# Causal attention plus routed-LoRA gate: a hand-synchronised five-engine pipeline driven by one static job plan, with hi/lo float32r matmuls

A Trainium2 kernel in raw Bass, reviewed for correctness before it was run.

## The reference

~~~python
import numpy as np
import jax
import jax.numpy as jnp
def _softmax(x, axis=-1):
    return jax.nn.softmax(x, axis=axis)
def _gelu(x):
    return jax.nn.gelu(x, approximate=True)
def _silu(x):
    return jax.nn.silu(x)
def _sigmoid(x):
    return jax.nn.sigmoid(x)
def _layernorm(x, axis=-1, eps=1e-05):
    m = jnp.mean(x, axis=axis, keepdims=True)
    v = jnp.var(x, axis=axis, keepdims=True)
    return (x - m) / jnp.sqrt(v + eps)
def _scatter_add(tgt, idx, src, axis=0):
    return tgt.at[idx].add(src)
def _segment_sum(src, seg, n):
    return jax.ops.segment_sum(src, seg, n)
kernel_name = 'mk_recurrent_d1_jaxref_r8_f07194'
def setup_inputs(seed: int=0):
    np.random.seed(seed)
    _w = jnp.asarray
    def _L0_attn_setup():
        import jax, jax.numpy as jnp
        import numpy as np
        key = jax.random.key(seed)
        ks = jax.random.split(key, 5)
        B, S, D = (1, 512, 256)
        H, Dh = (16, 128)
        scale = 1.0 / np.sqrt(D).astype(np.float32)
        return {'x': jax.random.normal(ks[0], (B, S, D), dtype=jnp.float32), 'W_K': jax.random.normal(ks[1], (H, Dh, D), dtype=jnp.float32) * scale, 'W_Q': jax.random.normal(ks[2], (H, Dh, D), dtype=jnp.float32) * scale, 'W_V': jax.random.normal(ks[3], (H, Dh, D), dtype=jnp.float32) * scale, 'W_O': jax.random.normal(ks[4], (D, H * Dh), dtype=jnp.float32) * scale}
    _L0_attn_in = _L0_attn_setup()
    def _L0_ffn_setup():
        import jax, jax.numpy as jnp
        import numpy as np
        B_, S, D = (4, 512, 256)
        OUT = 256
        E, R = (8, 16)
        ALPHA = 32.0
        SCALING = ALPHA / R
        key = jax.random.key(seed)
        ks = jax.random.split(key, 6)
        x = jax.random.normal(ks[0], (B_, S, D), dtype=jnp.float32)
        W_base = jax.random.normal(ks[1], (OUT, D), dtype=jnp.float32) * D ** (-0.5)
        b_base = jax.random.normal(ks[2], (OUT,), dtype=jnp.float32) * 0.01
        router_W = jax.random.normal(ks[3], (E, D), dtype=jnp.float32) * D ** (-0.5)
        A = jax.random.normal(ks[4], (E, R, D), dtype=jnp.float32) * D ** (-0.5)
        Bw = jax.random.normal(ks[5], (E, OUT, R), dtype=jnp.float32) * 0.02
        return {'x': x, 'W_base': W_base, 'b_base': b_base, 'router_W': router_W, 'A': A, 'Bw': Bw}
    _L0_ffn_in = _L0_ffn_setup()
    _d = {'L0_attn_x': _L0_attn_in['x'], 'L0_attn_W_K': _L0_attn_in['W_K'], 'L0_attn_W_Q': _L0_attn_in['W_Q'], 'L0_attn_W_V': _L0_attn_in['W_V'], 'L0_attn_W_O': _L0_attn_in['W_O'], 'L0_ffn_W_base': _L0_ffn_in['W_base'], 'L0_ffn_b_base': _L0_ffn_in['b_base'], 'L0_ffn_router_W': _L0_ffn_in['router_W'], 'L0_ffn_A': _L0_ffn_in['A'], 'L0_ffn_Bw': _L0_ffn_in['Bw']}
    _x0 = _d['L0_attn_x']
    _d['L0_attn_x'] = jax.random.normal(jax.random.fold_in(jax.random.key(seed), 1), (1, 2048, 256), dtype=_x0.dtype)
    del _x0
    return _d
def reference(L0_attn_x, L0_attn_W_K, L0_attn_W_Q, L0_attn_W_V, L0_attn_W_O, L0_ffn_W_base, L0_ffn_b_base, L0_ffn_router_W, L0_ffn_A, L0_ffn_Bw):
    def _L0_attn_ref(x, W_K, W_Q, W_V, W_O):
        import jax, jax.numpy as jnp
        import numpy as np
        b, pos, d_model = x.shape
        d_head = W_K.shape[1]
        k = jnp.einsum('ihd,bpd->biph', W_K, x)
        q = jnp.einsum('ihd,bpd->biph', W_Q, x)
        v = jnp.einsum('ihd,bpd->biph', W_V, x)
        scores = jnp.einsum('biph,biqh->biqp', k, q)
        mask = jnp.tril(jnp.ones((pos, pos), dtype=x.dtype))
        masked = scores * mask - jnp.float32(10000000000.0) * (1.0 - mask)
        attn = jax.nn.softmax(masked / jnp.sqrt(jnp.float32(d_head)), axis=-1)
        z = jnp.einsum('biqp,biph->biqh', attn, v)
        z_flat = jnp.transpose(z, (0, 2, 1, 3)).reshape(b, pos, -1)
        out = jnp.einsum('df,bqf->bqd', W_O, z_flat)
        return out
    def _L0_ffn_ref(x, W_base, b_base, router_W, A, Bw):
        import jax, jax.numpy as jnp
        import numpy as np
        B_, S, D = (4, 512, 256)
        OUT = 256
        E, R = (8, 16)
        ALPHA = 32.0
        SCALING = ALPHA / R
        base_out = jnp.einsum('bsd,od->bso', x, W_base) + b_base
        logits = jnp.einsum('bsd,ed->bse', jax.lax.stop_gradient(x), router_W)
        routing_probs = jax.nn.softmax(logits, axis=-1)
        expert_idx = jnp.argmax(routing_probs, axis=-1)
        onehot = jax.nn.one_hot(expert_idx, E, dtype=x.dtype)
        h = jnp.einsum('bsd,erd->bser', x, A)
        h = h * onehot[..., None]
        delta = jnp.einsum('bser,eor->bso', h, Bw)
        return base_out + delta * SCALING
    x = L0_attn_x
    xn = _layernorm(x, axis=-1)
    s = _L0_attn_ref(xn, L0_attn_W_K, L0_attn_W_Q, L0_attn_W_V, L0_attn_W_O)
    g = _silu(_L0_ffn_ref(xn, L0_ffn_W_base, L0_ffn_b_base, L0_ffn_router_W, L0_ffn_A, L0_ffn_Bw))
    x = x + s * g
    return x
_drawn_inputs = setup_inputs
def setup_inputs(seed=0):
    import zlib
    import numpy as np
    out = dict(_drawn_inputs(seed))
    spreads = {}
    factors = {'L0_ffn_b_base': 25.325}
    for name, (base, spread) in spreads.items():
        noise = np.random.default_rng([zlib.crc32(name.encode()), seed]).standard_normal(out[name].shape)
        drawn = base * np.exp(spread * noise) if base else spread * noise
        out[name] = jnp.asarray(drawn.astype(out[name].dtype))
    for name, factor in factors.items():
        out[name] = (out[name] * factor).astype(out[name].dtype)
    return out
~~~

## The kernel

A first version; none has passed the check yet.

The kernel computes layernorm, 16-head causal attention, an expert-routed LoRA gate with SiLU and the residual add, with semaphores written by hand. PE, ScalarE, VectorE and GpSimd walk the same job list per pair of heads, so they stay in step while projections, row maxima, score tiles and value tiles interleave. The float32 operands of the `mm3` matmuls are split into float32r high and low parts and multiplied in three passes. The softmax shift and causal mask are added inside PSUM by extra matmuls, and the gate is computed after the last pair in PSUM banks 0–3.

~~~python
from collections import namedtuple
from contextlib import ExitStack
import concourse.bass as bass
from concourse import mybir
ALU = mybir.AluOpType
ACT = mybir.ActivationFunctionType
AX = mybir.AxisListType.X
F32 = mybir.dt.float32
F32R = mybir.dt.float32r
BF16 = mybir.dt.bfloat16
P = 128
TB = 4
BW = TB * P
LAG = 3
PROBS = LAG + 1
SCORE_BANKS = 3
AUX_BANKS = 3
MASKED = -1.0e10
SCALING = 2.0
EPS = 1e-5
Score = namedtuple("Score", "n head g kt")
Value = namedtuple("Value", "n head g kt")
RowMax = namedtuple("RowMax", "aux head g q c last")
Project = namedtuple("Project", "aux ev which head b")
ProjectV = namedtuple("ProjectV", "aux ev b half")
SplitZ = namedtuple("SplitZ", "gi")
Sums = namedtuple("Sums", "aux gi")
Out = namedtuple("Out", "aux gi half")
Normed = namedtuple("Normed", "aux ev c b")
def number(kinds):
    plan, aux, ev = [], 0, 0
    for kind, args in kinds:
        if kind in (Normed, Project, ProjectV):
            plan.append(kind(aux, ev, *args))
            ev += 1
        elif kind in (RowMax, Sums, Out):
            plan.append(kind(aux, *args))
        else:
            plan.append(kind(*args))
            continue
        aux += 1
    return plan, aux, ev
def row_maxes(head, g):
    jobs = [(q, c) for c in range(g + 1) for q in range(TB)]
    return [(RowMax, (head, g, q, c, k == len(jobs) - 1)) for k, (q, c) in enumerate(jobs)]
def plan_start(NB):
    kinds = [(Normed, (c, b)) for b in range(NB) for c in range(2)]
    kinds += [(Project, (w, 0, b)) for b in range(2) for w in "kq"]
    return number(kinds + row_maxes(0, 0))
def plan_pair(NB, last):
    steps = [(h, g, kt) for h in range(2) for g in range(NB) for kt in range(TB * (g + 1))]
    kinds, n, closing = [], 0, []
    for h in range(2):
        for g in range(NB):
            fill = []
            if h == 0:
                fill += [(ProjectV, (b, half)) for b in {0: (0, 1), 1: (2,), 2: (3,)}.get(g, ()) for half in range(2)]
            ahead = (h, g + 2) if g + 2 < NB else (h + 1, g + 2 - NB)
            nxt = (h, g + 1) if g + 1 < NB else (h + 1, 0)
            maxes = row_maxes(*nxt) if not (last and nxt[0] == 2) else []
            proj = [(Project, (w, *ahead)) for w in "kq"] if not (last and ahead[0] == 2) else []
            tail = []
            if h == 1 and g == NB - 1:
                tail, proj = proj, []
            half = len(maxes) // 2
            fill += maxes[:half] + proj + maxes[half:]
            count = TB * (g + 1)
            spread = count - 3 if h == 1 and g == NB - 1 else count
            done = 0
            for s in range(count):
                kinds.append((Score, (n, *steps[n])))
                if n >= LAG:
                    m = n - LAG
                    kinds.append((Value, (m, *steps[m])))
                    if closing:
                        kinds.append(closing.pop(0))
                    if m + 1 < len(steps) and steps[m + 1][:2] != steps[m][:2]:
                        gi = steps[m][0] * NB + steps[m][1]
                        kinds.append((SplitZ, (gi,)))
                        closing = [(Sums, (gi,)), (Out, (gi, 0)), (Out, (gi, 1))]
                upto = min(len(fill), -(-len(fill) * (s + 1) // spread))
                kinds += fill[done:upto]
                done = max(done, upto)
                n += 1
    for m in range(len(steps) - LAG, len(steps)):
        kinds.append((Value, (m, *steps[m])))
    gi = 2 * NB - 1
    kinds.append((SplitZ, (gi,)))
    kinds += tail[:1] + [(Sums, (gi,))] + tail[1:] + [(Out, (gi, 0)), (Out, (gi, 1))]
    return number(kinds)
def attention_layer(nc, x, wqk, wv, wo, ffn_w, lora_b, bias, out):
    S, D = x.shape[1], x.shape[2]
    DC = D // P
    NT, NB = S // P, S // BW
    H = wqk.shape[1]
    PAIRS = H // 2
    E = 8
    R = lora_b.shape[0] // E
    FW = D + E + E * R
    SCALE = float(P) ** -0.5
    assert DC == 2 and NT == TB * NB and H % 2 == 0 and E * R == P
    start_plan, START_AUX, START_EV = plan_start(NB)
    pair_plan, PAIR_AUX, PAIR_EV = plan_pair(NB, False)
    last_plan, LAST_AUX, LAST_EV = plan_pair(NB, True)
    TILES = 2 * TB * NB * (NB + 1) // 2
    GROUPS = 2 * NB
    with ExitStack() as ctx:
        def sb(name, shape, dt=F32):
            return ctx.enter_context(nc.sbuf_tensor(name, shape, dt))
        def sem(name):
            return ctx.enter_context(nc.semaphore(name))
        xT_hi, xT_lo = (sb(f"xT_{s}", [P, DC, S], F32R) for s in ("hi", "lo"))
        kT_hi, kT_lo = (sb(f"kT_{s}", [P, 6, BW], F32R) for s in ("hi", "lo"))
        qT_hi, qT_lo = (sb(f"qT_{s}", [P, NB, BW], F32R) for s in ("hi", "lo"))
        v_hi, v_lo = (sb(f"v_{s}", [P, NT, 2 * P], F32R) for s in ("hi", "lo"))
        probs = sb("probs", [P, PROBS, BW])
        p_hi, p_lo = (sb(f"p_{s}", [P, PROBS, BW], F32R) for s in ("hi", "lo"))
        z_hi, z_lo = (sb(f"z_{s}", [P, BW], F32R) for s in ("hi", "lo"))
        colsum = sb("colsum", [P, 2, BW])
        cs_hi, cs_lo = (sb(f"cs_{s}", [P, BW], F32R) for s in ("hi", "lo"))
        shift = sb("shift", [P, 2, TB, P], F32R)
        partmax = sb("partmax", [P, 2, TB, NB])
        rowmax = sb("rowmax", [P, 2, TB])
        rinv = sb("rinv", [P, 2, TB])
        acc = sb("acc", [P, NT, D])
        wraw = sb("wraw", [P, 3, BW])
        wqk_hi, wqk_lo = (sb(f"wqk_{s}", [P, 2, 2, DC, P], F32R) for s in ("hi", "lo"))
        wv_hi, wv_lo = (sb(f"wv_{s}", [P, DC, 2 * P], F32R) for s in ("hi", "lo"))
        wo_hi, wo_lo = (sb(f"wo_{s}", [P, 2, D], F32R) for s in ("hi", "lo"))
        ident = sb("ident", [P, P])
        neg_ident = sb("neg_ident", [P, P])
        ident_bf = sb("ident_bf", [P, P], BF16)
        mask_bf = sb("mask_bf", [P, P], BF16)
        mask_rows = sb("mask_rows", [P, BW])
        masked_row = sb("masked_row", [P, BW])
        zeros = sb("zeros", [P, P])
        ones = sb("ones", [P, P])
        ones_r = sb("ones_r", [P, P], F32R)
        stats = sb("stats", [P, NT, 6])
        moments = sb("moments", [P, NT, 2])
        rstd = sb("rstd", [P, 6, NT])
        rank = sb("rank", [P, TB, E])
        route = sb("route", [P, 6, TB, E])
        routed = sb("routed", [P, TB, E * R])
        rT_hi, rT_lo = (sb(f"rT_{s}", [P, TB, P], F32R) for s in ("hi", "lo"))
        gate = sb("gate", [P, 2, TB, D])
        ps = ctx.enter_context(nc.psum_tensor("ps", [P, 8, BW], F32))
        st = [ps[:, k, :] for k in range(SCORE_BANKS)]
        zb = [ps[:, SCORE_BANKS + k, :] for k in range(2)]
        aux = [ps[:, SCORE_BANKS + 2 + k, :] for k in range(AUX_BANKS)]
        x_in = [sem(f"x_in{b}") for b in range(NB)]
        wqk_in, wv_in, wo_in = sem("wqk_in"), sem("wv_in"), sem("wo_in")
        weight_hi = sem("weight_hi")
        wqk_ready, wv_ready, wo_ready = sem("wqk_ready"), sem("wv_ready"), sem("wo_ready")
        consts = sem("consts")
        made = sem("made")
        moments_done = sem("moments_done")
        sqrt_done = sem("sqrt_done")
        normed = sem("normed")
        acc_zero = sem("acc_zero")
        aux_full = sem("aux_full")
        aux_hi = sem("aux_hi")
        aux_free = sem("aux_free")
        max_ready = sem("max_ready")
        shift_ready = sem("shift_ready")
        scores_ready = sem("scores_ready")
        probs_ready = sem("probs_ready")
        hi_ready = sem("hi_ready")
        lo_ready = sem("lo_ready")
        sum_done = sem("sum_done")
        z_full = sem("z_full")
        z_hi_ready, z_lo_ready = sem("z_hi_ready"), sem("z_lo_ready")
        cs_hi_ready, cs_lo_ready = sem("cs_hi_ready"), sem("cs_lo_ready")
        rinv_ready = sem("rinv_ready")
        ffn_in = sem("ffn_in")
        ffn_w_ready = sem("ffn_w_ready")
        base_full = sem("base_full")
        routing = sem("routing")
        routed_ready = sem("routed_ready")
        routedT = sem("routedT")
        routedT_hi, routedT_lo = sem("routedT_hi"), sem("routedT_lo")
        lora_done = sem("lora_done")
        biased = sem("biased")
        gated = sem("gated")
        x_again = [sem(f"x_again{k}") for k in range(2)]
        attended = sem("attended")
        result = sem("result")
        stored = sem("stored")
        def k_slot(head, b):
            return NB + b if head % 2 and b < 2 else b
        def columns(t):
            return P * (t.kt % TB) if t.kt // TB == t.g else 0
        def tiles_until(gi):
            return sum(TB * (k % NB + 1) for k in range(gi + 1))
        def mm3(dst, w_hi, w_lo, m_hi, m_lo, first=True, last=True):
            nc.tensor.matmul(dst, w_hi, m_hi, start=first, stop=False)
            nc.tensor.matmul(dst, w_hi, m_lo, start=False, stop=False)
            return nc.tensor.matmul(dst, w_lo, m_hi, start=False, stop=last)
        def f32(ap):
            return ap.bitcast(F32)
        def evacuated(job):
            src = aux[job.aux % AUX_BANKS]
            if isinstance(job, Normed):
                cols = slice(job.b * BW, (job.b + 1) * BW)
                return src, xT_hi[:, job.c, cols], xT_lo[:, job.c, cols]
            if isinstance(job, ProjectV):
                t = TB * job.b + 2 * job.half
                return (src.rearrange("p (t n) -> p t n", t=2), v_hi[:, t:t + 2, :], v_lo[:, t:t + 2, :])
            hi, lo = (qT_hi, qT_lo) if job.which == "q" else (kT_hi, kT_lo)
            slot = job.b if job.which == "q" else k_slot(job.head, job.b)
            return src, hi[:, slot, :], lo[:, slot, :]
        block = ctx.enter_context(nc.Block())
        @block.sync
        def _(sp):
            xt = x[0].rearrange("(b t p) d -> b p t d", p=P, t=TB)
            for b in range(NB):
                sp.dma_start(acc[:, TB * b:TB * (b + 1), :], xt[b]).then_inc(x_in[b], 16)
                if b == 0:
                    sp.dma_start(wraw[:, 0, :], wqk[:, 0, :]).then_inc(wqk_in, 16)
                    sp.dma_start(wraw[:, 1, :], wv[:, 0, :]).then_inc(wv_in, 16)
                    sp.dma_start(wraw[:, 2, :], wo[:, 0, :]).then_inc(wo_in, 16)
            def loads(i, last):
                sp.wait_ge(wqk_ready, 2 * i + 1)
                sp.dma_start(wraw[:, 0, :], wqk[:, 2 * i + 1, :] if last else
                             wqk[:, bass.ds(2 * i + 1, 1), :].rearrange("p a n -> p (a n)")).then_inc(wqk_in, 16)
                if last:
                    return
                for raw, src, ready, arrived in ((1, wv, wv_ready, wv_in), (2, wo, wo_ready, wo_in)):
                    sp.wait_ge(ready, i + 1)
                    sp.dma_start(wraw[:, raw, :], src[:, bass.ds(i + 1, 1), :].rearrange("p a n -> p (a n)"))\
                      .then_inc(arrived, 16)
                sp.wait_ge(wqk_ready, 2 * i + 2)
                sp.dma_start(wraw[:, 0, :], wqk[:, bass.ds(2 * i + 2, 1), :].rearrange("p a n -> p (a n)"))\
                  .then_inc(wqk_in, 16)
            with sp.Fori(0, PAIRS - 1) as i:
                loads(i, False)
            loads(PAIRS - 1, True)
            sp.wait_ge(wqk_ready, H)
            sp.wait_ge(wv_ready, PAIRS)
            sp.wait_ge(wo_ready, PAIRS)
            for c in range(DC):
                sp.dma_start(wraw[:, c, 0:FW], ffn_w[:, c, :]).then_inc(ffn_in, 16)
            sp.dma_start(wraw[:, 2, 0:D], lora_b).then_inc(ffn_in, 16)
            sp.dma_start(wraw[:, 2, D:2 * D], bias.partition_broadcast(P)).then_inc(ffn_in, 16)
            out_t = out[0].rearrange("(b t p) d -> b p t d", p=P, t=TB)
            sp.wait_ge(lo_ready, PAIRS * TILES)
            sp.wait_ge(sum_done, PAIRS * TILES)
            for b in range(NB):
                k = b % 2
                if b >= 2:
                    sp.wait_ge(result, b - 1)
                sp.dma_start(probs[:, 2 * k:2 * k + 2, :].rearrange("p a (t d) -> p (a t) d", d=D), xt[b])\
                  .then_inc(x_again[k], 16)
                if b:
                    sp.wait_ge(result, b)
                    sp.dma_start(out_t[b - 1], acc[:, TB * (b - 1):TB * b, :]).then_inc(stored, 16)
            sp.wait_ge(result, NB)
            sp.dma_start(out_t[NB - 1], acc[:, TB * (NB - 1):, :]).then_inc(stored, 16)
            sp.wait_ge(stored, 16 * NB)
        @block.gpsimd
        def _(pool):
            splits = [0]
            def split_weights(raw, hi, lo, arrived, count, nth, ready):
                pool.wait_ge(arrived, count)
                nc.gpsimd.tensor_copy(hi, raw).then_inc(weight_hi, 1)
                pool.wait_ge(weight_hi, nth)
                nc.gpsimd.tensor_tensor(lo, raw, f32(hi), ALU.subtract).then_inc(ready, 1)
            def flat(t):
                return t.rearrange("p a b -> p (a b)") if len(t.shape) == 3 else t.rearrange("p a b c -> p (a b c)")
            nc.gpsimd.memset(ident[:, :], 0.0).then_inc(made, 1)
            nc.gpsimd.memset(neg_ident[:, :], 0.0).then_inc(made, 1)
            nc.gpsimd.memset(ident_bf[:, :], 0.0).then_inc(made, 1)
            nc.gpsimd.memset(mask_bf[:, :], 0.0).then_inc(made, 1)
            nc.gpsimd.memset(mask_rows[:, :], 0.0).then_inc(made, 1)
            nc.gpsimd.memset(zeros[:, :], 0.0)
            nc.gpsimd.memset(ones[:, :], 1.0).then_inc(made, 1)
            for e in range(E):
                nc.gpsimd.memset(rank[:, :, e:e + 1], float(E - e))
            pool.wait_ge(made, 6)
            diagonal = dict(compare_op=ALU.not_equal, base=0, pattern=[[-1, P]], channel_multiplier=1)
            nc.gpsimd.affine_select(out=ident[:, :], in_=ident[:, :], fill=1.0, **diagonal)
            nc.gpsimd.affine_select(out=neg_ident[:, :], in_=neg_ident[:, :], fill=-1.0, **diagonal)
            nc.gpsimd.affine_select(out=ident_bf[:, :], in_=ident_bf[:, :], fill=1.0, **diagonal)
            nc.gpsimd.affine_select(out=mask_bf[:, :], in_=mask_bf[:, :], compare_op=ALU.is_ge, fill=MASKED,
                                    base=0, pattern=[[1, P]], channel_multiplier=-1)
            nc.gpsimd.affine_select(out=mask_rows[:, BW - P:], in_=mask_rows[:, BW - P:], compare_op=ALU.is_ge,
                                    fill=MASKED, base=0, pattern=[[-1, P]], channel_multiplier=1)
            nc.gpsimd.tensor_copy(ones_r[:, :], ones[:, :]).then_inc(consts, 1)
            split_weights(wraw[:, 0, :], flat(wqk_hi[:, 0]), flat(wqk_lo[:, 0]), wqk_in, 16, 1, wqk_ready)
            split_weights(wraw[:, 1, :], flat(wv_hi[:, :, :]), flat(wv_lo[:, :, :]), wv_in, 16, 2, wv_ready)
            def make_shift(job, block_no):
                pool.wait_ge(max_ready, block_no)
                k = job.g % 2
                nc.gpsimd.tensor_tensor(
                    shift[:, k, :, :], neg_ident[:, None, :].broadcast_to([P, TB, P]),
                    rowmax[:, k, :][:, :, None].broadcast_to([P, TB, P]), ALU.mult).then_inc(shift_ready, 1)
            for job in start_plan:
                if isinstance(job, RowMax) and job.last:
                    pool.wait_ge(aux_full, len([j for j in start_plan if isinstance(j, Normed)]))
                    nc.gpsimd.memset(acc[:, :, :], 0.0).then_inc(acc_zero, 1)
                    make_shift(job, 1)
            def pair(i, plan, last):
                groups = 1
                for job in plan:
                    if isinstance(job, RowMax) and job.last:
                        groups += 1
                        make_shift(job, i * GROUPS + groups)
                    if not isinstance(job, Score):
                        continue
                    n, c0 = job.n, columns(job)
                    gi = job.head * NB + job.g
                    total, tile = colsum[:, gi % 2, :], probs[:, n % PROBS, :]
                    pool.wait_ge(probs_ready, i * TILES + n + 1)
                    if job.kt == 0:
                        if job.g == 0:
                            nc.gpsimd.tensor_tensor(total[:, 0:P], tile[:, 0:P], zeros[:, :], ALU.add)
                    elif job.kt == 1:
                        before = probs[:, (n - 1) % PROBS, :]
                        nc.gpsimd.tensor_tensor(total[:, c0:], before[:, c0:], tile[:, c0:], ALU.add)\
                          .then_inc(sum_done, 2)
                    else:
                        pool.wait_ge(sum_done, i * TILES + n)
                        nc.gpsimd.tensor_tensor(total[:, c0:], total[:, c0:], tile[:, c0:], ALU.add)\
                          .then_inc(sum_done, 1)
                    hi_no = 4 * i + 2
                    if n == 1:
                        split_weights(wraw[:, 2, :], flat(wo_hi[:, :, :]), flat(wo_lo[:, :, :]),
                                      wo_in, 16 * (i + 1), hi_no + 1, wo_ready)
                    if n == 6:
                        split_weights(wraw[:, 0, :], flat(wqk_hi[:, 1]), flat(wqk_lo[:, 1]),
                                      wqk_in, 16 * (2 * i + 2), hi_no + 2, wqk_ready)
                    if n == TILES // 2 + 6 and not last:
                        split_weights(wraw[:, 0, :], flat(wqk_hi[:, 0]), flat(wqk_lo[:, 0]),
                                      wqk_in, 16 * (2 * i + 3), hi_no + 3, wqk_ready)
                    if n == TILES // 2 + 14 and not last:
                        split_weights(wraw[:, 1, :], flat(wv_hi[:, :, :]), flat(wv_lo[:, :, :]),
                                      wv_in, 16 * (i + 2), hi_no + 4, wv_ready)
            with pool.Fori(0, PAIRS - 1) as i:
                pair(i, pair_plan, False)
            pair(PAIRS - 1, last_plan, True)
            hi_no = 4 * (PAIRS - 1) + 4
            for c in range(DC):
                split_weights(wraw[:, c, 0:FW], flat(wqk_hi[:, c])[:, 0:FW], flat(wqk_lo[:, c])[:, 0:FW],
                              ffn_in, 64, hi_no + c + 1, ffn_w_ready)
            split_weights(wraw[:, 2, 0:D], wv_hi[:, 0, :], wv_lo[:, 0, :], ffn_in, 64, hi_no + DC + 1, ffn_w_ready)
        @block.scalar
        def _(act):
            act.wait_ge(moments_done, 1)
            nc.scalar.activation(rstd[:, 1, :], rstd[:, 0, :], ACT.Sqrt).then_inc(sqrt_done, 1)
            def walk(plan, i, aux0, ev0):
                groups = 0
                for job in plan:
                    if isinstance(job, (Normed, Project, ProjectV)):
                        src, hi, _ = evacuated(job)
                        act.wait_ge(aux_full, aux0 + job.aux + 1)
                        nc.scalar.activation(hi, src, ACT.Copy).then_inc(aux_hi, 1)
                    elif isinstance(job, Score):
                        n, c0 = job.n, columns(job)
                        k = n % PROBS
                        act.wait_ge(scores_ready, i * TILES + n + 1)
                        if n >= PROBS:
                            act.wait_ge(sum_done, i * TILES + n - PROBS + 1)
                        src = st[n % SCORE_BANKS][:, c0:]
                        nc.scalar.activation(probs[:, k, c0:], src, ACT.Exp, scale=SCALE).then_inc(probs_ready, 1)
                        nc.scalar.activation(p_hi[:, k, c0:], src, ACT.Exp, scale=SCALE).then_inc(hi_ready, 1)
                    elif isinstance(job, SplitZ):
                        groups += 1
                        act.wait_ge(z_full, i * GROUPS + groups)
                        nc.scalar.activation(z_hi[:, :], zb[job.gi % 2], ACT.Copy).then_inc(z_hi_ready, 1)
                        act.wait_ge(sum_done, i * TILES + tiles_until(job.gi))
                        nc.scalar.activation(cs_hi[:, :], colsum[:, job.gi % 2, :], ACT.Copy)\
                          .then_inc(cs_hi_ready, 1)
            walk(start_plan, 0, 0, 0)
            with act.Fori(0, PAIRS - 1) as i:
                walk(pair_plan, i, START_AUX + i * PAIR_AUX, 0)
            walk(last_plan, PAIRS - 1, START_AUX + (PAIRS - 1) * PAIR_AUX, 0)
            for b in range(NB):
                act.wait_ge(routedT, b + 1)
                nc.scalar.activation(rT_hi[:, :, :].rearrange("p t n -> p (t n)"), aux[b % 2], ACT.Copy)\
                  .then_inc(routedT_hi, 1)
                act.wait_ge(biased, b + 1)
                g = gate[:, b % 2, :, :]
                nc.scalar.activation(g, g, ACT.Silu).then_inc(gated, 1)
        @block.vector
        def _(dve):
            for b in range(NB):
                dve.wait_ge(x_in[b], 16)
                for t in range(TB * b, TB * (b + 1)):
                    op = nc.vector.bn_stats(stats[:, t, :], acc[:, t, :])
            op.then_inc(normed, 1)
            dve.wait_ge(normed, 1)
            for t in range(NT):
                op = nc.vector.bn_aggr(moments[:, t, :], stats[:, t, :])
            op.then_inc(normed, 1)
            dve.wait_ge(normed, 2)
            nc.vector.tensor_scalar(rstd[:, 0, :], moments[:, :, 1], EPS, None, ALU.add).then_inc(moments_done, 1)
            dve.wait_ge(sqrt_done, 1)
            r, v = rstd[:, 2, :], rstd[:, 0, :]
            nc.vector.reciprocal(r, rstd[:, 1, :]).then_inc(normed, 1)
            dve.wait_ge(normed, 3)
            nc.vector.tensor_tensor(rstd[:, 3, :], r, r, ALU.mult).then_inc(normed, 1)
            dve.wait_ge(normed, 4)
            nc.vector.scalar_tensor_tensor(rstd[:, 4, :], rstd[:, 3, :], -0.5, v, ALU.mult, ALU.mult)\
              .then_inc(normed, 1)
            dve.wait_ge(normed, 5)
            nc.vector.scalar_tensor_tensor(rstd[:, 5, :], rstd[:, 4, :], 1.5, r, ALU.add, ALU.mult)\
              .then_inc(normed, 1)
            dve.wait_ge(normed, 6)
            for t in range(NT):
                nc.vector.tensor_scalar(acc[:, t, :], acc[:, t, :], moments[:, t, 0:1], rstd[:, 5, t:t + 1],
                                        ALU.subtract, ALU.mult).then_inc(normed, 1)
            dve.wait_ge(consts, 1)
            def lo_part(i, n, c0):
                k = n % PROBS
                dve.wait_ge(hi_ready, i * TILES + n + 1)
                nc.vector.tensor_tensor(p_lo[:, k, c0:], probs[:, k, c0:], f32(p_hi[:, k, c0:]), ALU.subtract)\
                  .then_inc(lo_ready, 1)
            def walk(plan, i, aux0, ev0, maxima, first_groups):
                waiting, groups = [], 0
                for job in plan:
                    if isinstance(job, (Normed, Project, ProjectV)):
                        src, hi, lo = evacuated(job)
                        dve.wait_ge(aux_hi, ev0 + job.ev + 1)
                        nc.vector.tensor_tensor(lo, src, f32(hi), ALU.subtract).then_inc(aux_free, 1)
                    elif isinstance(job, RowMax):
                        src = aux[job.aux % AUX_BANKS]
                        dst = partmax[:, job.g % 2, job.q, job.c:job.c + 1]
                        dve.wait_ge(aux_full, aux0 + job.aux + 1)
                        if job.c < job.g:
                            nc.vector.reduce_max(dst, src, axis=AX).then_inc(aux_free, 1)
                        else:
                            w = P * (job.q + 1)
                            nc.vector.tensor_tensor_reduce(
                                out=masked_row[:, 0:w], in0=src[:, 0:w], in1=mask_rows[:, BW - w:], scale=1.0,
                                scalar=-3.0e38, op0=ALU.add, op1=ALU.max, accum_out=dst).then_inc(aux_free, 1)
                        if job.last:
                            groups += 1
                            dve.wait_ge(aux_free, aux0 + job.aux + 1)
                            nc.vector.reduce_max(rowmax[:, job.g % 2, :], partmax[:, job.g % 2, :, 0:job.g + 1],
                                                 axis=AX).then_inc(max_ready, 1)
                    elif isinstance(job, Score):
                        if waiting:
                            lo_part(i, *waiting.pop(0))
                        waiting.append((job.n, columns(job)))
                    elif isinstance(job, Value):
                        while waiting and waiting[0][0] <= job.n:
                            lo_part(i, *waiting.pop(0))
                    elif isinstance(job, SplitZ):
                        done = i * GROUPS + job.gi + 1
                        dve.wait_ge(z_hi_ready, done)
                        nc.vector.tensor_tensor(z_lo[:, :], zb[job.gi % 2], f32(z_hi[:, :]), ALU.subtract)\
                          .then_inc(z_lo_ready, 1)
                        dve.wait_ge(cs_hi_ready, done)
                        nc.vector.tensor_tensor(cs_lo[:, :], colsum[:, job.gi % 2, :], f32(cs_hi[:, :]),
                                                ALU.subtract).then_inc(cs_lo_ready, 1)
                    elif isinstance(job, Sums):
                        dve.wait_ge(aux_full, aux0 + job.aux + 1)
                        src = aux[job.aux % AUX_BANKS][:, 0:2 * TB].rearrange("p (t k) -> p t k", k=2)
                        nc.vector.reciprocal(rinv[:, job.gi % 2, :], src[:, :, 0]).then_inc(aux_free, 1)
                    elif isinstance(job, Out):
                        dve.wait_ge(aux_full, aux0 + job.aux + 1)
                        if job.half == 0:
                            sums_aux = max(j.aux for j in plan if isinstance(j, Sums) and j.gi == job.gi)
                            dve.wait_ge(aux_free, aux0 + sums_aux + 1)
                        for k in range(2):
                            q = 2 * job.half + k
                            dst = acc[:, TB * (job.gi % NB) + q, :]
                            op = nc.vector.scalar_tensor_tensor(
                                dst, aux[job.aux % AUX_BANKS][:, k * D:(k + 1) * D],
                                rinv[:, job.gi % 2, q:q + 1], dst, ALU.mult, ALU.add)
                        op.then_inc(aux_free, 1)
            walk(start_plan, 0, 0, 0, 0, 0)
            dve.wait_ge(acc_zero, 1)
            with dve.Fori(0, PAIRS - 1) as i:
                walk(pair_plan, i, START_AUX + i * PAIR_AUX, START_EV + i * PAIR_EV, 1, 0)
            walk(last_plan, PAIRS - 1, START_AUX + (PAIRS - 1) * PAIR_AUX, START_EV + (PAIRS - 1) * PAIR_EV, 1, 0)
            def bcast(ap, k):
                return ap[:, :, None].broadcast_to([P, TB, k])
            for b in range(NB):
                banks = ps[:, TB * (b % 1):TB * (b % 1) + TB, :]
                dve.wait_ge(base_full, b + 1)
                logits, step = banks[:, :, D:D + E], 6 * b
                def chain(op):
                    nonlocal step
                    step += 1
                    op.then_inc(routing, 1)
                    dve.wait_ge(routing, step)
                chain(nc.vector.reduce_max(route[:, 0, :, 0], logits, axis=AX))
                chain(nc.vector.tensor_tensor(route[:, 1], logits, bcast(route[:, 0, :, 0], E), ALU.is_equal))
                chain(nc.vector.tensor_tensor(route[:, 2], route[:, 1], rank[:, :, :], ALU.mult))
                chain(nc.vector.reduce_max(route[:, 3, :, 0], route[:, 2], axis=AX))
                chain(nc.vector.tensor_tensor(route[:, 4], route[:, 2], bcast(route[:, 3, :, 0], E), ALU.is_equal))
                chain(nc.vector.tensor_scalar(route[:, 5], route[:, 4], SCALING, None, ALU.mult))
                for t in range(TB):
                    op = nc.vector.tensor_tensor(
                        routed[:, t, :].rearrange("p (e r) -> p e r", e=E),
                        banks[:, t, D + E:FW].rearrange("p (e r) -> p e r", e=E),
                        route[:, 5, t, :][:, :, None].broadcast_to([P, E, R]), ALU.mult)
                op.then_inc(routed_ready, 1)
                dve.wait_ge(routedT_hi, b + 1)
                nc.vector.tensor_tensor(rT_lo[:, :, :].rearrange("p t n -> p (t n)"), aux[b % 2],
                                        f32(rT_hi[:, :, :].rearrange("p t n -> p (t n)")), ALU.subtract)\
                  .then_inc(routedT_lo, 1)
                dve.wait_ge(lora_done, b + 1)
                g, a = gate[:, b % 2, :, :], acc[:, TB * b:TB * (b + 1), :]
                nc.vector.tensor_tensor(g, banks[:, :, 0:D],
                                        wraw[:, 2, D:2 * D][:, None, :].broadcast_to([P, TB, D]), ALU.add)\
                  .then_inc(biased, 1)
                dve.wait_ge(gated, b + 1)
                nc.vector.tensor_tensor(a, a, g, ALU.mult).then_inc(attended, 1)
                dve.wait_ge(attended, b + 1)
                dve.wait_ge(x_again[b % 2], 16 * (b // 2 + 1))
                k = b % 2
                nc.vector.tensor_tensor(a, a, probs[:, 2 * k:2 * k + 2, :].rearrange("p a (t d) -> p (a t) d", d=D),
                                        ALU.add).then_inc(result, 1)
        @block.tensor
        def _(pe):
            pe.wait_ge(consts, 1)
            def walk(plan, i, aux0, start):
                made = {}
                for job in plan:
                    if hasattr(job, "aux"):
                        dst = aux[job.aux % AUX_BANKS]
                        if not (start and job.aux < AUX_BANKS):
                            pe.wait_ge(aux_free, aux0 + max(job.aux - AUX_BANKS + 1, 0))
                    if isinstance(job, Normed):
                        for t in range(TB):
                            tok = TB * job.b + t
                            pe.wait_ge(normed, 6 + tok + 1)
                            op = nc.tensor.transpose(dst[:, t * P:(t + 1) * P],
                                                     acc[:, tok, job.c * P:(job.c + 1) * P], ident[:, :])
                        op.then_inc(aux_full, 1)
                        made["x", 0, job.b] = job.aux
                    elif isinstance(job, Project):
                        if start:
                            pe.wait_ge(wqk_ready, 1)
                            pe.wait_ge(aux_free, aux0 + made["x", 0, job.b] + 1)
                        else:
                            pe.wait_ge(wqk_ready, 2 * i + job.head + 1)
                        w, par = "qk".index(job.which), job.head % 2
                        cols = slice(job.b * BW, (job.b + 1) * BW)
                        for c in range(DC):
                            op = mm3(dst, wqk_hi[:, par, w, c, :], wqk_lo[:, par, w, c, :],
                                     xT_hi[:, c, cols], xT_lo[:, c, cols], c == 0, c == DC - 1)
                        op.then_inc(aux_full, 1)
                        made["qk", job.head, job.b] = job.aux
                    elif isinstance(job, ProjectV):
                        pe.wait_ge(wv_ready, i + 1)
                        for t in range(2):
                            tok = TB * job.b + 2 * job.half + t
                            tile = slice(tok * P, (tok + 1) * P)
                            for c in range(DC):
                                op = mm3(dst[:, t * 2 * P:(t + 1) * 2 * P], xT_hi[:, c, tile], xT_lo[:, c, tile],
                                         wv_hi[:, c, :], wv_lo[:, c, :], c == 0, c == DC - 1)
                        op.then_inc(aux_full, 1)
                        made["v", 0, job.b] = job.aux
                    elif isinstance(job, RowMax):
                        if job.q == 0 and job.c == 0:
                            at = made.get(("qk", job.head, job.g))
                            pe.wait_ge(aux_free, aux0 + (at + 1 if at is not None else 0))
                        w = P * (job.q + 1) if job.c == job.g else BW
                        nc.tensor.matmul(dst[:, 0:w], qT_hi[:, job.g, job.q * P:(job.q + 1) * P],
                                         kT_hi[:, k_slot(job.head, job.c), 0:w], start=True, stop=True)\
                          .then_inc(aux_full, 1)
                    elif isinstance(job, Score):
                        n, c0 = job.n, columns(job)
                        if job.kt == 0:
                            pe.wait_ge(shift_ready, i * GROUPS + job.head * NB + job.g + 1)
                        if n >= SCORE_BANKS:
                            pe.wait_ge(hi_ready, i * TILES + n - SCORE_BANKS + 1)
                        dst = st[n % SCORE_BANKS][:, c0:]
                        slot, tile = k_slot(job.head, job.kt // TB), slice(P * (job.kt % TB), P * (job.kt % TB + 1))
                        mm3(dst, kT_hi[:, slot, tile], kT_lo[:, slot, tile], qT_hi[:, job.g, c0:],
                            qT_lo[:, job.g, c0:], True, False)
                        if job.kt // TB == job.g:
                            nc.tensor.matmul(dst[:, 0:P], ident_bf[:, :], mask_bf[:, :], start=False, stop=False)
                        nc.tensor.matmul(dst, ones_r[:, :],
                                         shift[:, job.g % 2, :, :].rearrange("p t n -> p (t n)")[:, c0:],
                                         start=False, stop=True).then_inc(scores_ready, 1)
                    elif isinstance(job, Value):
                        n, c0 = job.n, columns(job)
                        gi, k = job.head * NB + job.g, n % PROBS
                        at = made.get(("v", 0, job.kt // TB))
                        if job.head == 0 and job.kt == TB * job.g:
                            pe.wait_ge(aux_free, aux0 + at + 1)
                        pe.wait_ge(lo_ready, i * TILES + n + 1)
                        dst = zb[gi % 2][:, c0:]
                        cols = slice(P * job.head, P * (job.head + 1))
                        op = mm3(dst, v_hi[:, job.kt, cols], v_lo[:, job.kt, cols], p_hi[:, k, c0:],
                                 p_lo[:, k, c0:], job.kt == 0, job.kt == TB * (job.g + 1) - 1)
                        if job.kt == TB * (job.g + 1) - 1:
                            op.then_inc(z_full, 1)
                    elif isinstance(job, Sums):
                        pe.wait_ge(cs_lo_ready, i * GROUPS + job.gi + 1)
                        for q in range(TB):
                            tile = slice(q * P, (q + 1) * P)
                            nc.tensor.matmul(dst[:, 2 * q:2 * q + 2], cs_hi[:, tile], ones_r[:, 0:2],
                                             start=True, stop=False)
                            op = nc.tensor.matmul(dst[:, 2 * q:2 * q + 2], cs_lo[:, tile], ones_r[:, 0:2],
                                                  start=False, stop=True)
                        op.then_inc(aux_full, 1)
                    elif isinstance(job, Out):
                        pe.wait_ge(wo_ready, i + 1)
                        pe.wait_ge(z_lo_ready, i * GROUPS + job.gi + 1)
                        for k in range(2):
                            tile = slice((2 * job.half + k) * P, (2 * job.half + k + 1) * P)
                            op = mm3(dst[:, k * D:(k + 1) * D], z_hi[:, tile], z_lo[:, tile],
                                     wo_hi[:, job.gi // NB, :], wo_lo[:, job.gi // NB, :])
                        op.then_inc(aux_full, 1)
            walk(start_plan, 0, 0, True)
            with pe.Fori(0, PAIRS - 1) as i:
                walk(pair_plan, i, START_AUX + i * PAIR_AUX, False)
            walk(last_plan, PAIRS - 1, START_AUX + (PAIRS - 1) * PAIR_AUX, False)
            pe.wait_ge(ffn_w_ready, DC + 1)
            pe.wait_ge(aux_free, START_AUX + (PAIRS - 1) * PAIR_AUX + LAST_AUX)
            for b in range(NB):
                if b:
                    pe.wait_ge(biased, b)
                for t in range(TB):
                    tok = TB * b + t
                    tile = slice(tok * P, (tok + 1) * P)
                    for c in range(DC):
                        w_hi, w_lo = (w[:, c].rearrange("p a b c -> p (a b c)")[:, 0:FW] for w in (wqk_hi, wqk_lo))
                        op = mm3(ps[:, t, 0:FW], xT_hi[:, c, tile], xT_lo[:, c, tile], w_hi, w_lo,
                                 c == 0, c == DC - 1)
                op.then_inc(base_full, 1)
                pe.wait_ge(routed_ready, b + 1)
                for t in range(TB):
                    op = nc.tensor.transpose(aux[b % 2][:, t * P:(t + 1) * P], routed[:, t, :], ident[:, :])
                op.then_inc(routedT, 1)
                pe.wait_ge(routedT_lo, b + 1)
                for t in range(TB):
                    dst = ps[:, t, 0:D]
                    for k, (a, w) in enumerate(((rT_hi, wv_hi), (rT_hi, wv_lo), (rT_lo, wv_hi))):
                        op = nc.tensor.matmul(dst, a[:, t, :], w[:, 0, :], start=False, stop=k == 2,
                                              skip_group_check=True)
                op.then_inc(lora_done, 1)
def kernel(L0_attn_x, L0_attn_W_K, L0_attn_W_Q, L0_attn_W_V, L0_attn_W_O, L0_ffn_W_base, L0_ffn_b_base,
           L0_ffn_router_W, L0_ffn_A, L0_ffn_Bw):
    import numpy as np
    import concourse.bacc as bacc
    from concourse.bass_utils import run_bass_kernel_spmd
    f = np.ascontiguousarray
    x = f(np.asarray(L0_attn_x))
    H, Dh, D = L0_attn_W_Q.shape
    DC = D // 128
    def chunked(w):
        w = np.asarray(w)
        w = w.reshape(w.shape[:-1] + (DC, 128))
        return np.moveaxis(w, (-1, -2), (0, -2))
    wqk = f(np.stack([chunked(L0_attn_W_Q), chunked(L0_attn_W_K)], axis=2)).reshape(128, H, 2 * DC * Dh)
    wv = chunked(np.asarray(L0_attn_W_V).reshape(H // 2, 2 * Dh, D))
    wv = f(wv).reshape(128, H // 2, DC * 2 * Dh)
    wo = f(np.asarray(L0_attn_W_O).reshape(D, H, Dh).transpose(2, 1, 0)).reshape(Dh, H // 2, 2 * D)
    E, R, _ = L0_ffn_A.shape
    ffn_w = np.concatenate([np.asarray(L0_ffn_W_base), np.asarray(L0_ffn_router_W),
                            np.asarray(L0_ffn_A).reshape(E * R, D)], axis=0)
    ffn_w = f(chunked(ffn_w))
    lora_b = f(np.asarray(L0_ffn_Bw).transpose(0, 2, 1)).reshape(E * R, D)
    arrays = {"x": x, "wqk": wqk, "wv": wv, "wo": wo, "ffn_w": ffn_w, "lora_b": lora_b,
              "bias": f(np.asarray(L0_ffn_b_base))}
    nc = bacc.Bacc("TRN2", target_bir_lowering=False, num_devices=1)
    args = [nc.dram_tensor(f"{n}_dram", a.shape, mybir.dt.from_np(a.dtype), kind="ExternalInput").ap()
            for n, a in arrays.items()]
    out = nc.dram_tensor("out_dram", x.shape, mybir.dt.from_np(x.dtype), kind="ExternalOutput").ap()
    attention_layer(nc, *args, out)
    r = run_bass_kernel_spmd(nc, [{f"{n}_dram": a for n, a in arrays.items()}], core_ids=[0])
    return r.results[0]["out_dram"]
~~~

## The check

The check is the build for the chip, then a run in the instruction-level simulator with its race detector on. The run must end, and the outputs must be finite and agree with the reference within bounds. The ways it can end:

A. it passes
B. a data race: two accesses to the same memory (SBUF, PSUM or DRAM) that nothing orders, a PSUM bank conflict among them
C. a semaphore race: a wait that different increments can meet, or an increment or clear that is not ordered with a wait and can change what the wait sees
D. deadlock or hang: instructions wait on each other for ever, whether the build finds the cycle, the simulator stops, or the run times out
E. NaN or inf turns up in an output or on the way
F. wrong values: finite, but they differ from the reference by more than the check allows
G. a read of memory that was never written or still holds another tile's data, or an access out of bounds
H. the build refuses the kernel: no space, an operand or instruction that the hardware rules do not allow, or a check of the builder such as low-precision accumulation
I. the chip stops the program with an error

## The review, before the run

Numbers used: NB=4, TILES=80, GROUPS=8, START_AUX=16, START_EV=12, PAIR_AUX=128, PAIR_EV=24.

**Score banks and probability slots.**
- Score n reuses `st[n % 3]` after `hi_ready >= n-2`. For n<3 of a later pair there is no wait, but Value 79 of the previous pair waited for `lo_ready`, which implies all of its Exps.
- ScalarE rewrites slot n%4 after `scores_ready` n. PE issued Value n-4 before Score n, so the `p_hi`/`p_lo` reads and the VectorE read of `probs` are over.
- The GpSimd read is covered by `sum_done >= n-3`. A kt=0 tile adds nothing and kt=1 adds 2, so the count is n+1 after every tile except kt=0. The kt=1 read of the previous slot is therefore protected.
- For n<4 of a new pair, `SplitZ(7)` has already waited for 80 more on `sum_done`.

**Column sums and z.** The tightest case is group 4, only four tiles long.
- `SplitZ(3)` falls at step 42, `Sums(3)` at 43 and the two `Out` jobs at 44 and 45. Value 43 and `SplitZ(4)` come at 46.
- `z_hi`, `z_lo`, `cs_hi` and `cs_lo` are thus read before they are rewritten.
- `colsum[1]` is rewritten at tile 45, after `Sums(3)`. `zb[1]` restarts at step 47, after both `Out(3)` jobs.

**Aux banks.** PE, ScalarE and VectorE count in plan order. Bank numbering restarts each pair, and `max(job.aux - AUX_BANKS + 1, 0)` makes the first three jobs wait for everything earlier. ScalarE reads before VectorE through `aux_hi`, so no bank has two readers at once.

**k and q slots.** Odd heads keep blocks 0 and 1 in slots 4 and 5. Head 1 block 2 overwrites slot 2 in group (1,0), after the last (0,3) score. Head 2 block 0 takes slot 0 in group (1,2), when head 1 uses 4, 5, 2 and 3. Safe.

**V readiness.** Group 0 has 14 filler jobs over 4 steps, so all four `ProjectV` jobs land at step 0. Value 0 comes at step 3, and `made["v",0,0]` names the second half. The later V blocks also come first in their groups.

**Weights.** `wqk_ready` reaches 1+14+1=16, `wv_ready` 8 and `wo_ready` 8, matching the loader. `weight_hi` advances four per pair in the loop and two in the last pair. Each weight DMA waits until the previous contents were split. `ffn_in` is waited for at its full 64.

**Shift.** `max_ready` and `shift_ready` start at 1 and gain 8 per pair, 7 in the last. Buffer parity alternates across heads (block 3, then 0).

**Progress.** Each wait refers to an earlier plan item or an earlier stage of the same item. The deferred `lo_part` is flushed at the next Score or, at the latest, at the matching Value. No cycle found.

**Same-engine dependences.** Reads of `partmax`, `rinv`, the routing rows and `acc` follow a semaphore directly or through PE. `neg_ident` is ordered through `consts` and `max_ready`.

**Final phase.**
- Banks 0–3 are reused after `biased`, and aux banks alternate.
- The LoRA matmuls with `start=False` add onto columns whose written-bits the base group set, as the Trainium skill's PSUM page describes.
- x is reloaded into `probs` only after 640 on both `lo_ready` and `sum_done`.

**Layouts and masks.** The host reshapes give [128,H,2,DC,Dh], [128,DC,392] and [E*R,OUT], as the matmuls index them. `mask_bf` is key by query and `mask_rows` query by key; both signs are right. Trimmed columns are never read.

**Numerics.** Rounding of the shift cancels in softmax. The dropped lo×lo term is near float32 rounding. The rank trick picks the first maximum, as argmax does.

**Space.** SBUF totals 209,856 bytes per partition. The Trainium skill's SBUF page gives about 208 KiB usable (212,992), leaving about 3 KiB. PSUM uses exactly eight banks.

**Least trusted:** builder and simulator acceptance. The doubtful points are:
- `then_inc(sum_done, 2)` on a compute instruction;
- float32r outputs from GpSimd;
- thousands of waits on loop expressions;
- a `zb` group started on 512 columns and stopped on the last 128. This is sound if groups follow the 2 KiB zero region.

Nothing in the code shows any of these being refused.

Chances: A 0.57, B 0.08, C 0.03, D 0.05, E 0.02, F 0.07, G 0.04, H 0.13, I 0.01.

Forecast: A

## The result

The version failed with a data race.

~~~text
RaceCondition: Single-core race (core 0)
WRITE(masked_row) without proper synchronization with prior op WRITE(masked_row) which is DVE instruction #66, but this WRITE is only synchronized with DVE instructions through #64.
Prior Instruction I-2040 : DVE TENSOR_TENSOR_REDUCE_ADD_MAX wait:S[aux_full]>=13 out=[dt.float32@masked_row_set:[[512, 128], [1, 128]], dt.float32@partmax_set:[[32, 128], [1, 1]]] in=[dt.float32@ps_set+2560:[[4096, 128], [1, 128]], dt.float32@mask_rows_set+384:[[512, 128], [1, 128]], -300000000000000000000000000000000000000, 1] isa_opcode=174 verify=True op_name=TENSOR_TENSOR_REDUCE_ADD_MAX rd1_en=True subdim=0 shape=CustomDveShape.TTSS imm2=0.0 row=1 perf_max=0 stateful=False 
Current Instruction I-2042 : DVE TENSOR_TENSOR_REDUCE_ADD_MAX wait:S[aux_full]>=14 out=[dt.float32@masked_row_set:[[512, 128], [1, 256]], dt.float32@partmax_set+4:[[32, 128], [1, 1]]] in=[dt.float32@ps_set+3072:[[4096, 128], [1, 256]], dt.float32@mask_rows_set+256:[[512, 128], [1, 256]], -300000000000000000000000000000000000000, 1] isa_opcode=174 verify=True op_name=TENSOR_TENSOR_REDUCE_ADD_MAX rd1_en=True subdim=0 shape=CustomDveShape.TTSS imm2=0.0 row=1 perf_max=0 stateful=False 
~~~

## The repair

A later version passed the same check. Against the failing version:

~~~diff
--- before.py
+++ after.py
@@ -132,8 +132,8 @@
         ident_bf = sb("ident_bf", [P, P], BF16)
         mask_bf = sb("mask_bf", [P, P], BF16)
         mask_rows = sb("mask_rows", [P, BW])
-        masked_row = sb("masked_row", [P, BW])
         zeros = sb("zeros", [P, P])
+        wait_slot = sb("wait_slot", [P, AUX_BANKS])
         ones = sb("ones", [P, P])
         ones_r = sb("ones_r", [P, P], F32R)
         stats = sb("stats", [P, NT, 6])
@@ -144,6 +144,8 @@
         routed = sb("routed", [P, TB, E * R])
         rT_hi, rT_lo = (sb(f"rT_{s}", [P, TB, P], F32R) for s in ("hi", "lo"))
         gate = sb("gate", [P, 2, TB, D])
+        masked_row = gate[:, :, :, :].rearrange("p a t d -> p (a t d)")[:, 0:AUX_BANKS * BW]\
+            .rearrange("p (k n) -> p k n", k=AUX_BANKS)
         ps = ctx.enter_context(nc.psum_tensor("ps", [P, 8, BW], F32))
         st = [ps[:, k, :] for k in range(SCORE_BANKS)]
         zb = [ps[:, SCORE_BANKS + k, :] for k in range(2)]
@@ -262,7 +264,8 @@
             splits = [0]
             def split_weights(raw, hi, lo, arrived, count, nth, ready):
                 pool.wait_ge(arrived, count)
-                nc.gpsimd.tensor_copy(hi, raw).then_inc(weight_hi, 1)
+                nc.gpsimd.tensor_tensor(hi, raw, zeros[:, 0:1].broadcast_to([P, raw.shape[-1]]), ALU.add)\
+                  .then_inc(weight_hi, 1)
                 pool.wait_ge(weight_hi, nth)
                 nc.gpsimd.tensor_tensor(lo, raw, f32(hi), ALU.subtract).then_inc(ready, 1)
             def flat(t):
@@ -430,8 +433,10 @@
                             nc.vector.reduce_max(dst, src, axis=AX).then_inc(aux_free, 1)
                         else:
                             w = P * (job.q + 1)
+                            k = job.aux % AUX_BANKS
+                            nc.vector.memset(wait_slot[:, k:k + 1], 0.0)
                             nc.vector.tensor_tensor_reduce(
-                                out=masked_row[:, 0:w], in0=src[:, 0:w], in1=mask_rows[:, BW - w:], scale=1.0,
+                                out=masked_row[:, k, 0:w], in0=src[:, 0:w], in1=mask_rows[:, BW - w:], scale=1.0,
                                 scalar=-3.0e38, op0=ALU.add, op1=ALU.max, accum_out=dst).then_inc(aux_free, 1)
                         if job.last:
                             groups += 1
~~~

## Which parts matter

Each of these was run through the same check:

- only the part of the repair at lines 147 to 147 (from `ps = ctx.enter_context(nc.psum_tensor("ps", [P, 8, BW], F32))`) of the failing version: was refused by the build ("IndexError: slice (Some(0), Some(128), None) for dimension 1 is out of range [0, 3] for [128, 3, 512] /   line 668, in kernel: attention_layer(nc, *args, out) /   line 386, in attention_layer: @block.vector")
- only the part of the repair at lines 265 to 265 (from `nc.gpsimd.tensor_copy(hi, raw).then_inc(weight_hi, 1)`) of the failing version: failed with a data race, as before
- the repair without its part at lines 265 to 265 (from `nc.gpsimd.tensor_copy(hi, raw).then_inc(weight_hi, 1)`) of the failing version: passed the check
- the repair without its part at lines 433 to 434 (from `nc.vector.tensor_tensor_reduce(`) of the failing version: was refused by the build ("IndexError: slice (Some(0), Some(128), None) for dimension 1 is out of range [0, 3] for [128, 3, 512] /   line 669, in kernel: attention_layer(nc, *args, out) /   line 387, in attention_layer: @block.vector")

## Why

**The fault.** `masked_row` is one buffer, `masked_row = sb("masked_row", [P, BW])`. Every diagonal row maximum writes its masked tile there through `out=masked_row[:, 0:w]`. Nothing reads that tile; the result used is `accum_out=dst`. Two such reductions in a row both write columns 0 to 127, and no semaphore orders the second behind the first.

**Which two.** In the start plan, aux jobs 0–7 are `Normed`, 8–11 are `Project`, and 12–15 are the row maxima of block 0. The tool's `aux_full>=13` and `>=14` are therefore aux 12 and 13. The offsets agree: `ps_set+2560` and `+3072` are aux banks 0 and 1, and the widths are 128 and 256.

**Why "through #64".** The count below takes VectorE instructions from 1, without waits:
- `bn_stats` is 1–16 and `bn_aggr` is 17–32.
- The five `rstd` instructions are 33–37 and the normalisations are 38–53.
- The eight `Normed` subtracts are 54–61 and the four `Project` subtracts are 62–65.
- The reduction of aux 12 is 66, and that of aux 13 is 67.

Before its matmul for aux 13, PE waits `aux_free` for `max(job.aux - AUX_BANKS + 1, 0)`, which is 11. The eleventh increment comes from the subtract of aux 10, instruction 64. VectorE's wait on `aux_full` 14 carries that knowledge back and no more. Instruction 66 lies outside it, which is the message exactly.

In general a job on aux j knows that j-3 has finished. A scratch buffer of depth one that neighbouring jobs write needs j-1.

**What cures it.** The repair gives the scratch `AUX_BANKS` slots (line 147) and writes `out=masked_row[:, k, 0:w]` with `k = job.aux % AUX_BANKS` (lines 433–434). The earlier writer of a slot is then at least three aux jobs back within a pair, and the existing `aux_free` wait covers it. At a pair's start, the first three jobs wait for all earlier releases. This is real ordering and not a silenced check.

The runs show that these two parts belong together. Line 147 alone, and the repair without lines 433–434, were both refused with an `IndexError`, because `masked_row[:, 0:w]` then slices the three-slot dimension. Those refusals say nothing about the race itself.

**Placing the slots.** They are a view of `gate`, which has 2048 floats per partition against 1536 needed. `gate` is first written after `lora_done`. PE reaches that point only after waiting for `aux_free` through the last pair, so the two uses do not overlap. Three separate slots would add 4,096 bytes to the review's 209,856, making 213,952 against about 212,992 usable (not run).

**What has nothing to do with it.** Line 265 replaces `nc.gpsimd.tensor_copy(hi, raw)` with an add of zero. That change alone left the race, and the repair without it passed.

**Not settled.** The part at lines 433–434 also holds `nc.vector.memset(wait_slot[:, k:k + 1], 0.0)`, which comes between the `aux_full` wait and the reduction. No run separates it from the slot index, so whether the memset is needed is unknown. A VectorE wait on `aux_free` before each diagonal reduction, with one buffer kept, should also order the writes, at the price of a wait each time (not run).

## On a chip

Probably no harm: by the code nothing ever reads `masked_row`, so whichever write lands last changes no result, and each reduction's used output goes to its own element of `partmax`. This rests on the code alone; no run on a chip is shown.

## The review in hindsight

The step that fell short is "**Same-engine dependences.** Reads of `partmax`, `rinv`, the routing rows and `acc` follow a semaphore directly or through PE." It lists only buffers that are read. It does not take up same-engine writes after writes, and `masked_row`, which is written and never read, appears nowhere in the review.

The needed numbers were close at hand. The aux section rests on a release three jobs back, from `max(job.aux - AUX_BANKS + 1, 0)`. Setting that distance of three against a scratch buffer of depth one, with `row_maxes` placing four diagonal jobs together at c = g, shows that aux 13 knows aux 10 has finished and not aux 12.

"Least trusted" went to builder and simulator acceptance, and B got 0.08. The points doubted there, such as `then_inc(sum_done, 2)` and GpSimd's float32r outputs, were unchanged in the repair without line 265, which passed. The checks of score banks, probability slots, column sums and weights found no race, and the passing repair leaves that ordering as it was.

## What to carry to other kernels

In a hand-synchronised kernel, list every operand an instruction writes, including an `out` that nobody reads, and check write against write on the same engine. The race detector did not take issue order on VectorE as ordering. Compare a scratch buffer's depth with the distance that the semaphores prove: if releases run three jobs behind, a scratch that neighbouring jobs write needs at least three slots, or a wait or an explicit drain of its own.
